# A change to a kernel

A Trainium2 kernel in raw Bass. Each change is traced through the code before it is run; then its result is given, and at the end why.

## The inputs

The reference program's inputs, by name, type and shape:

~~~text
x: float32 [64, 256, 256]
ctx_768: float32 [64, 120, 192]
L0_xattn_Wq: float32 [256, 256]
L0_xattn_Wk: float32 [192, 256]
L0_xattn_Wv: float32 [192, 256]
L0_xattn_Wo: float32 [256, 256]
L0_xattn_bo: float32 [256]
L0_ffn_ln1_g: float32 [256]
L0_ffn_ln1_b: float32 [256]
L0_ffn_w1: float32 [1024, 256]
L0_ffn_b1: float32 [1024]
L0_ffn_ln2_g: float32 [1024]
L0_ffn_ln2_b: float32 [1024]
L0_ffn_w2: float32 [256, 1024]
L0_ffn_b2: float32 [256]
~~~

## The kernel

This version passes the check below. Parts that the changes do not touch are left out, as marked.

~~~python
from contextlib import ExitStack
import numpy as np
import concourse.bass as bass
from concourse import mybir
P = 128
ALU = mybir.AluOpType
ACT = mybir.ActivationFunctionType
AX = mybir.AxisListType
F32 = mybir.dt.float32
F16 = mybir.dt.float16
BF16 = mybir.dt.bfloat16
HEADS = 8
LN_EPS = 1e-5
QMAX = 127.0
CLIP = 1e-5
MAGIC = 12582912.0
def live(b, n):
    return not isinstance(b, int) or 0 <= b < n
def after(eng, sem, count):
    if not (isinstance(count, int) and count <= 0):
        eng.wait_ge(sem, count)
def steps(eng, first, last, skew_first, skew_last, body, unroll=2, aside={}):
# ... lines 23 to 34 left out
def xattn_ffn(nc, x, ctx_kv, wq, wk, wv, wo, bo, ln1_g, ln1_b, w1, b1, ln2_g, ln2_b, w2, b2, out):
    NB, ROWS, D = x.shape
    _, KV, DC = ctx_kv.shape
    F = w1.shape[0]
    T = ROWS // P
    C = D // P
    CP = DC // 2
    FC = F // P
    HD = D // HEADS
    HC = HEADS // C
    SCALE = float(HD) ** -0.5
    TERMS = 3 * HD
    STACK = TERMS + 2
    NBIAS = 6
    with ExitStack() as ctx:
        def sb(name, shape, dt=F32, scope=ctx):
            return scope.enter_context(nc.sbuf_tensor(name, shape, dt))
        def sem(name):
            return ctx.enter_context(nc.semaphore(name))
        banks = ctx.enter_context(nc.psum_tensor("banks", [P, 8, 512], F32))
# ... lines 55 to 61 left out
        SR = 32 // (C * T)
# ... lines 63 to 216 left out
        def left(b):
            return min(b, NB) if isinstance(b, int) else b
        N_CONST = 6 + C * T
        with nc.Block() as block:
            @block.sync
            def _(sp):
                for dst, src in (
                    (wk_sb[:, :, :], wk.rearrange("(c p) n -> p c n", p=CP)),
                    (wq_sb[:, :, :], wq.rearrange("(c p) n -> p c n", p=P)),
                    (wv_sb[:, :, :], wv.rearrange("(c p) n -> p c n", p=CP)),
                    (wo_sb[:, :, :], wo.rearrange("(c p) n -> p c n", p=P)),
                    (bo_bc[:, :], bo.rearrange("(a n) -> a n", a=1).to_broadcast([P, D])),
                ):
                    sp.dma_start(dst, src).then_inc(s_load, 16)
                def load_ffn_weights():
                    for dst, src in (
                        (w1_raw[:, :, :], w1.rearrange("(c p) n -> p c n", p=P)),
                        (w2_raw[:, :, :], w2.rearrange("(c p) n -> p c n", p=P)),
                        (b1_row[:, :], b1.rearrange("(a n) -> a n", a=1)),
                    ):
                        sp.dma_start(dst, src).then_inc(w_load, 16)
                    for dst, src in ((g1_bc, ln1_g), (b1n_bc, ln1_b), (b2_bc, b2)):
                        n = src.shape[0]
                        sp.dma_start(dst[:, :], src.rearrange("(a n) -> a n", a=1).to_broadcast([P, n])).then_inc(rows_load, 16)
                def place_bias():
                    sp.wait_ge(s_b1, 4)
                    for n, part in enumerate((0, 1, 2, 0, 1, 0)):
                        sp.dma_start(bias_mov[n:n + 1, :], b1_part[0:1, part, :]).then_inc(bias_load, 16)
                aside = {-4: load_ffn_weights, 3: place_bias}
                def restack(b, p):
                    sp.wait_ge(qlo_done, b + 1)
                    for n, (q, k) in enumerate(((0, 2), (1, 2), (0, 3))):
                        for j in range(HC):
                            sp.dma_start(stack[HD * n:HD * n + HD, p, :, j, :, :],
                                         parts[HD * j:HD * j + HD, p, q:k + 1:k - q, :, :]).then_inc(stacked[p], 16)
                def step(i, n):
                    p = n % 2
                    b = i - 2
                    if live(b, NB):
                        sp.wait_ge(h_centred, b + 1)
                        sp.dma_start(out[b].rearrange("(t p) n -> p t n", p=P), xr[:, p, :, :]).then_inc(x1_stored[p], 16)
                    if live(i + 2, NB):
                        restack(i + 2, p)
                    if live(i, NB):
                        after(sp, x1_stored[p], (i - p) * 8)
                        sp.dma_start(xr[:, p, :, :], x[i].rearrange("(t p) n -> p t n", p=P)).then_inc(xr_loaded[p], 16)
                    b = i + 4
                    if live(b, NB):
                        after(sp, ctxt_ps, b - 1)
                        sp.dma_start(ctx_in[:, p, :], ctx_kv[b]).then_inc(ctx_loaded[p], 16)
                sp.wait_ge(stack_ready, 4)
                steps(sp, A0, A1, L0, L1, step, 4, aside)
                for p in range(2):
                    sp.wait_ge(x1_stored[p], NB * 8)
                sp.wait_ge(bias_load, 16 * NBIAS)
            @block.gpsimd
            def _(pool):
# ... lines 274 to 286 left out
                def spreading():
                    pool.memset(spread[:, :, :], 0.0).then_inc(s_spread, 1)
                    n = 1
                    for c in range(C * T):
                        for j in range(HC):
                            pool.wait_ge(s_spread, n)
                            v = spread[:, c, 32 * j:32 * j + 32]
                            pool.affine_select(out=v, in_=v, compare_op=ALU.not_equal, fill=1.0,
                                               base=-(32 * j + SR * c), pattern=[[0, 32]],
                                               channel_multiplier=1).then_inc(s_spread, 1)
                            n += 1
                    pool.wait_ge(s_load, 16 * 5)
                def mean_weight():
                    pool.wait_ge(s_prep, 6)
                aside = {-5: identities, -3: spreading, 1: mean_weight}
                def load(b, p):
                    after(pool, xn_done, b - 1)
                    pool.dma_start(x_in[:, p, :, :], x[b].rearrange("(t p) n -> p t n", p=P)).then_inc(x_loaded[p], 16)
                def step(i, n):
                    p, q = n % 2, 1 - n % 2
                    b = i - 1
                    if live(b, NB):
                        pool.wait_ge(xr_loaded[q], (b - q) * 8 + 16)
                        for t in range(T):
                            last = pool.tensor_tensor(xr[:, q, t, :], xr[:, q, t, :], bo_bc[:, :], ALU.add)
                        last.then_inc(xr_done, 1)
                    if live(i + 5, NB):
                        load(i + 5, 1 - p)
                    b = i + 4
                    if live(b, NB):
                        pool.wait_ge(stats_done, b + 1)
                        pool.tensor_tensor(x_r[:, p, :], x_ve[:, p, :], neg_half[:, 0:T], ALU.pow).then_inc(pool_chain, 1)
                        after(pool, xt_ps, b - 1)
                        pool.wait_ge(pool_chain, b + 1)
                    c = i - 3
                    if live(c, NB):
                        after(pool, bias_kept, c - 1)
                        pool.wait_ge(h_scales, c + 1)
                        pool.tensor_tensor(h_qs[:, q, :], h_inv[:, q, :], q_max[:, :], ALU.mult)
                        pool.tensor_tensor(h_a[:, q, :], h_inv[:, q, :], inv_dq1[:, 0:1].to_broadcast([P, T]), ALU.mult).then_inc(split_chain, 1)
                    if live(b, NB):
                        for t in range(T):
                            last = pool.tensor_scalar(xn[:, p, t, :], x_in[:, p, t, :], x_nm[:, p, t:t + 1],
                                                      x_r[:, p, t:t + 1], ALU.add, ALU.mult)
                        last.then_inc(xn_done, 1)
                    b = i - 3
                    if live(b, NB):
                        pool.wait_ge(split_chain, b * 5 + 1)
                        pool.tensor_tensor(bias_p[:, q, :, 0:3], h_a[:, q, :].unsqueeze(2).to_broadcast([P, T, 3]),
                                           ones[:, 0:3 * T].rearrange("p (t n) -> p t n", t=T), ALU.mult).then_inc(split_chain, 1)
                        for t in range(T):
                            last = pool.tensor_scalar(h[:, q, t, :], h[:, q, t, :], h_qs[:, q, t:t + 1], MAGIC,
                                                      ALU.mult, ALU.add)
                        last.then_inc(hq_done, 1)
                        pool.wait_ge(split_chain, b * 5 + 2)
                        pool.tensor_tensor(h_res[:, q, :], h_a[:, q, :], bias_p[:, q, :, 0], ALU.subtract).then_inc(split_chain, 1)
                        pool.wait_ge(split_chain, b * 5 + 3)
                        pool.tensor_tensor(bias_p[:, q, :, 3:5], h_res[:, q, :].unsqueeze(2).to_broadcast([P, T, 2]),
                                           ones[:, 0:2 * T].rearrange("p (t n) -> p t n", t=T), ALU.mult).then_inc(split_chain, 1)
                        pool.wait_ge(split_chain, b * 5 + 4)
                        pool.tensor_tensor(h_res2[:, q, :], h_res[:, q, :], bias_p[:, q, :, 3], ALU.subtract).then_inc(split_chain, 1)
                        pool.wait_ge(split_chain, b * 5 + 5)
                        pool.tensor_tensor(bias_p[:, q, :, 5], h_res2[:, q, :], ones[:, 0:T], ALU.mult).then_inc(bias_done, 1)
                    b = i - 1
                    if live(b, NB):
                        pool.wait_ge(x1_norm, b + 1)
                        pool.tensor_tensor(f_r1[:, q, :], f_ve[:, q, :], neg_half[:, 0:T], ALU.pow).then_inc(f_chain, 1)
                        pool.wait_ge(f_chain, b * 6 + 1)
                        pool.tensor_tensor(f_sq[:, q, :], f_r1[:, q, :], f_r1[:, q, :], ALU.mult).then_inc(f_chain, 1)
                        pool.wait_ge(f_chain, b * 6 + 2)
                        pool.tensor_tensor(f_v2[:, q, :], f_sq[:, q, :], f_mv[:, q, :, 1], ALU.mult).then_inc(f_chain, 1)
                        pool.wait_ge(f_chain, b * 6 + 3)
                        pool.tensor_tensor(f_e2[:, q, :], f_v2[:, q, :], eps_t[:, :], ALU.add).then_inc(f_chain, 1)
                        pool.wait_ge(f_chain, b * 6 + 4)
                        pool.tensor_tensor(f_r2[:, q, :], f_e2[:, q, :], neg_half[:, 0:T], ALU.pow).then_inc(f_chain, 1)
                        pool.wait_ge(f_chain, b * 6 + 5)
                        pool.tensor_tensor(f_r[:, q, :], f_r1[:, q, :], f_r2[:, q, :], ALU.mult).then_inc(f_chain, 1)
                steps(pool, A0, A1, L0, L1, step, 4, aside)
            @block.vector
            def _(dve):
# ... lines 367 to 371 left out
                def fixed_rows():
                    for p in range(2):
                        dve.memset(stack[:, p, 1, :, :, :], 1.0).then_inc(stack_ready, 1)
                        dve.memset(parts[:, p, 2:4, :, KV:ROWS], 0.0).then_inc(stack_ready, 1)
                def magnitudes():
                    dve.wait_ge(w_load, 16 * 3)
                    for m, w in enumerate((w1_raw, w2_raw)):
                        dve.tensor_reduce(w_abs[:, m:m + 1], w[:, :, :], AX.XY, ALU.add,
                                          apply_absolute_value=True).then_inc(s_prep, 1)
                def ternary(m, w, wt):
                    dve.tensor_scalar(w[:, :, :], w[:, :, :], w_inv[:, m:m + 1], MAGIC, ALU.mult, ALU.add).then_inc(s_prep, 1)
                    dve.wait_ge(s_prep, 7 + 3 * m)
                    dve.tensor_scalar(w[:, :, :], w[:, :, :], MAGIC, 1.0, ALU.subtract, ALU.min).then_inc(s_prep, 1)
                    dve.wait_ge(s_prep, 8 + 3 * m)
                    dve.tensor_scalar(wt[:, :, :], w[:, :, :], -1.0, None, ALU.max).then_inc(s_prep, 1)
                def mean_magnitude():
                    rows()
                    dve.wait_ge(s_wtr, 1)
                    dve.tensor_scalar(w_mean[:, :], pair_b[:, 0, 0:2], 1.0 / (F * D), CLIP, ALU.mult, ALU.max).then_inc(s_prep, 1)
                    dve.wait_ge(s_prep, 3)
                    dve.reciprocal(w_inv[:, :], w_mean[:, :]).then_inc(s_prep, 1)
                    dve.tensor_scalar(dq_w[:, :], w_mean[:, :], 1.0 / QMAX, None, ALU.mult).then_inc(s_prep, 1)
                    dve.wait_ge(s_prep, 5)
                    dve.tensor_scalar(inv_dq1[:, :], w_inv[:, 0:1], QMAX, None, ALU.mult).then_inc(s_prep, 1)
                def first_weight():
                    ternary(0, w1_raw, w1_q)
                def second_weight():
                    ternary(1, w2_raw, w2_q)
                def rows():
                    dve.wait_ge(rows_load, 16 * 3)
                    dve.wait_ge(s_const, N_CONST)
                def split_bias():
                    dve.tensor_copy(b1_part[:, 0, :], b1_row[:, :]).then_inc(s_b1, 1)
                    dve.wait_ge(s_b1, 1)
                    dve.tensor_tensor(b1_res[:, :], b1_row[:, :], b1_part[:, 0, :], ALU.subtract).then_inc(s_b1, 1)
                    dve.wait_ge(s_b1, 2)
                    dve.tensor_copy(b1_part[:, 1, :], b1_res[:, :]).then_inc(s_b1, 1)
                    dve.wait_ge(s_b1, 3)
                    dve.tensor_tensor(b1_part[:, 2, :], b1_res[:, :], b1_part[:, 1, :], ALU.subtract).then_inc(s_b1, 1)
                aside = {-5: fixed_rows, -2: magnitudes, -1: mean_magnitude, 0: first_weight, 1: second_weight, 2: split_bias}
                def step(i, n):
                    p, q = n % 2, 1 - n % 2
                    def negated_max(b, q, t):
                        dve.wait_ge(max_ps, b * T + t + 1)
                        dve.tensor_reduce(neg_max[:, q, t, :].rearrange("p (h g) -> p g h", g=C),
                                          s_p[:, :, 0:HC * KV].rearrange("p g (h k) -> p g h k", h=HC),
                                          AX.X, ALU.max, negate=True).then_inc(max_done, 1)
# ... lines 419 to 443 left out
                    if live(b, NB):
                        dve.wait_ge(aggr_done, b + 1)
                        dve.tensor_scalar(x_nm[:, p, :], x_mv[:, p, :, 0], -1.0, None, ALU.mult)
                        dve.tensor_scalar(x_ve[:, p, :], x_mv[:, p, :, 1], LN_EPS, None, ALU.add).then_inc(stats_done, 1)
                    c = i - 2
                    if live(c, NB):
                        dve.wait_ge(h_centred, c + 1)
                        dve.wait_ge(f_chain, c * 6 + 6)
                        for t in range(T):
                            last = dve.scalar_tensor_tensor(out=h[:, p, t, :], in0=h[:, p, t, :],
                                                            scalar=f_r[:, p, t:t + 1], in1=b1n_bc[:, :],
                                                            op0=ALU.mult, op1=ALU.add)
                        last.then_inc(h_chain, 1)
                    if live(i + 1, NB):
                        negated_max(i + 1, q, 0)
                    b = i - 1
                    if live(b, NB):
                        dve.wait_ge(xr_done, b + 1)
                        dve.wait_ge(y_ps, b + 1)
                        for t in range(T):
                            last = dve.tensor_tensor(xr[:, q, t, :], y_p[:, t, :], xr[:, q, t, :], ALU.add)
                        last.then_inc(x1_done, 1)
                    b = i + 1
# ... lines 467 to 484 left out
                    if live(i, NB):
# ... lines 486 to 488 left out
                        dve.wait_ge(spread_ps, i + 1)
                        dve.tensor_tensor(o_t[:, p, :, :], spread_p, o_t[:, p, :, :], ALU.mult).then_inc(on_done, 1)
                    if live(b, NB):
                        if not live(i, NB):
# ... lines 493 to 500 left out
                    if live(b, NB):
                        dve.wait_ge(x1_chain, b + 1)
                        dve.tensor_scalar(f_ve[:, q, :], f_mv[:, q, :, 1], LN_EPS, None, ALU.add).then_inc(x1_norm, 1)
                    if live(c, NB):
                        dve.wait_ge(h_chain, c * 3 + 2)
                        dve.tensor_scalar(h_clip[:, p, :], h_max[:, p, :], CLIP, None, ALU.max).then_inc(h_chain, 1)
                    if live(b, NB):
                        after(dve, hq_cast, b - 1)
                        for t in range(T):
                            last = dve.scalar_tensor_tensor(out=h[:, q, t, :], in0=xr[:, q, t, :],
                                                            scalar=f_mv[:, q, t, 0:1], in1=g1_bc[:, :],
                                                            op0=ALU.subtract, op1=ALU.mult)
                        last.then_inc(h_centred, 1)
                    b = i - 3
                    if live(b, NB):
                        dve.wait_ge(bias_done, b + 1)
                        dve.tensor_tensor(bias_row[:, b, :, :], bias_p[:, q, :, :],
                                          ones[:, 0:T * NBIAS].rearrange("p (t n) -> p t n", t=T), ALU.mult).then_inc(bias_kept, 1)
                    if live(c, NB):
                        dve.wait_ge(h_chain, c * 3 + 3)
                        dve.reciprocal(h_inv[:, p, :], h_clip[:, p, :]).then_inc(h_scales, 1)
                        dve.tensor_tensor(h_dq[:, c, :], h_clip[:, p, :], dq_w[:, 0:1].to_broadcast([P, T]), ALU.mult)
                steps(dve, A0, A1, L0, L1, step, 4, aside)
            @block.scalar
            def _(act):
                def place_weights():
                    for n in range(1, C + 3):
                        act.wait_ge(s_wtr, n + 1)
                        t = (w1_t[:, n - 1, :] if n <= C else
                             w2_t[:, 4 * (n - C - 1):4 * (n - C), :].rearrange("p f n -> p (f n)"))
                        act.activation(t, pair_b[:, n % 2, :].bitcast(BF16), ACT.Copy).then_inc(s_wcp, 1)
                aside = {NB: place_weights}
                def exps(b, p, units):
                    for u in units:
                        if u == 0:
                            after(act, o_ps, b - 1)
                        act.wait_ge(sc_ps, b * 4 + u + 1)
                        act.activation(probs[:, p, 2 * u:2 * u + 2, :],
                                       sc_p[0:KV, u % 2, :].rearrange("p (h n) -> p h n", h=2),
                                       ACT.Exp, scale=SCALE).then_inc(probs_done, 1)
                def step(i, n):
                    p, q = n % 2, 1 - n % 2
                    b = i + 2
                    if live(b, NB):
                        after(act, stacked[p], (b - p) * 96)
                        act.wait_ge(k_ps, b + 1)
                        act.activation(parts[:, p, 2, :, 0:KV], k_p, ACT.Copy).then_inc(khi_done, 1)
                        act.wait_ge(q_ps, b + 1)
                        act.activation(parts[:, p, 0, :, :], q_p, ACT.Copy).then_inc(qhi_done, 1)
                    if live(i, NB):
                        exps(i, p, (0, 1, 2, 3))
                    if live(i, NB):
                        after(act, y_ps, i - 1)
                        act.wait_ge(ov_ps, i + 1)
                        act.activation(o_t[:, p, :, :], o_p, ACT.Copy).then_inc(ot_done, 1)
                    b = i + 3
                    if live(b, NB):
                        act.wait_ge(ctxt_ps, b + 1)
                        act.activation(ctx_t[:, q, :, :], ctxt_p, ACT.Copy).then_inc(ctxt_done, 1)
                        act.wait_ge(xt_ps, b + 1)
                        act.activation(xt[:, q, :, :], xt_p, ACT.Copy).then_inc(xt_done, 1)
                    b = i + 2
                    if live(b, NB):
                        act.wait_ge(v_ps, b + 1)
                        act.activation(v_sb[:, p, :], v_p, ACT.Copy).then_inc(v_done, 1)
                    b = i + 1
                    if live(b, NB):
                        after(act, sc_ps, 4 * (b - 1))
                        after(act, nm_stacked[q], (b - q) * 8)
                        act.wait_ge(nmt_ps, b + 1)
                        act.activation(nm_t[:, q, :], nmt_p, ACT.Copy).then_inc(nmt_done, 1)
                        act.wait_ge(nmt_done, b + 1)
                        act.dma_start(stack[TERMS:STACK, q, 0, :, :, :], nm_t[:, q, :]).then_inc(nm_stacked[q], 16)
                    b = i - 3
                    if live(b, NB):
                        act.wait_ge(hq_done, b + 1)
                        act.activation(hq[:, b, :, :], h[:, q, :, :], ACT.Copy, bias=-MAGIC).then_inc(hq_cast, 1)
                steps(act, A0, A1, L0, L1, step, 4, aside)
            @block.tensor
            def _(pe):
                def scores(b, p, units):
                    for u in units:
                        if u == 0:
                            pe.wait_ge(nm_stacked[p], (b - p) * 8 + 16)
                            after(pe, ot_done, b)
                        after(pe, probs_done, b * 4 + u - 1)
                        for n in range(2):
                            h = 2 * u + n
                            last = pe.matmul(sc_p[0:KV, u % 2, n * ROWS:(n + 1) * ROWS],
                                             stack[:, p, 1, h % HC, h // HC, 0:KV], stack[:, p, 0, h % HC, h // HC, :],
                                             start=True, stop=True)
                        last.then_inc(sc_ps, 1)
                def maxima(b, p, t):
                    if t == 0:
                        after(pe, nmt_done, b)
                        pe.wait_ge(stacked[p], (b - p) * 96 + 192)
                    after(pe, max_done, b * T + t)
                    for h in range(HEADS):
                        last = pe.matmul(s_p[:, h // HC, (h % HC) * KV:(h % HC + 1) * KV],
                                         stack[0:TERMS, p, 0, h % HC, h // HC, t * P:(t + 1) * P],
                                         stack[0:TERMS, p, 1, h % HC, h // HC, 0:KV], start=True, stop=True)
                    last.then_inc(max_ps, 1)
                pe.wait_ge(s_id, 6)
                pe.wait_ge(s_load, 16 * 5)
                def sum_magnitudes():
                    pe.wait_ge(s_prep, 2)
                    pe.wait_ge(s_const, N_CONST)
                    pe.matmul(pair_b[:, 0, 0:2], ones[:, :], w_abs[:, :], start=True, stop=True).then_inc(s_wtr, 1)
                def turn_first():
                    pe.wait_ge(s_prep, 9)
                    for c in range(C):
                        for f in range(FC):
                            mm = pe.transpose(pair_b[:, (c + 1) % 2, 64 * f:64 * f + 64].bitcast(BF16),
                                              w1_q[:, f, c * P:(c + 1) * P], ident_b[:, :])
                        mm.then_inc(s_wtr, 1)
                def turn_second():
                    pe.wait_ge(s_prep, 12)
                    for g in range(2):
                        n = C + 1 + g
                        pe.wait_ge(s_wcp, n - 2)
                        for f in range(4):
                            for c in range(C):
                                o = 64 * (2 * f + c)
                                mm = pe.transpose(pair_b[:, n % 2, o:o + 64].bitcast(BF16),
                                                  w2_q[:, c, (4 * g + f) * P:(4 * g + f + 1) * P], ident_b[:, :])
                        mm.then_inc(s_wtr, 1)
                def last_constants():
                    pe.wait_ge(stack_ready, 4)
                    pe.wait_ge(s_spread, 1 + C * T * HC)
                def before_scores():
                    sum_magnitudes()
                    last_constants()
                    pe.wait_ge(s_prep, 3)
                def turn_weights():
                    turn_first()
                    turn_second()
                aside = {-1: before_scores, NB: turn_weights}
                def step(i, n):
                    p, q = n % 2, 1 - n % 2
                    def project(t):
                        if t == 0:
                            after(pe, xt_done, left(i + 3))
                            pe.wait_ge(on_done, i)
                        for c in range(C):
                            last = pe.matmul(y_p[:, t, :], o_t[:, q, c, t * P:(t + 1) * P],
                                             wo_sb[:, c, :], start=(c == 0), stop=(c == C - 1))
                        if t == T - 1:
                            last.then_inc(y_ps, 1)
                    def query(b, m):
                        if m == 0:
                            after(pe, qlo_done, b)
                            pe.wait_ge(xt_done, b + 1)
                        for c in range(C):
                            last = pe.matmul(q_p[:, m, :], wq_sb[:, c, m * P:(m + 1) * P],
                                             xt[:, q, c, :], start=(c == 0), stop=(c == C - 1))
                        if m == C - 1:
                            last.then_inc(q_ps, 1)
                    if live(i - 1, NB):
                        project(0)
                    if live(i, NB):
                        scores(i, p, (0, 1))
                    if live(i - 1, NB):
                        project(1)
                    if live(i, NB):
                        scores(i, p, (2, 3))
                    if live(i + 1, NB):
                        maxima(i + 1, q, 0)
                    if live(i, NB):
                        pe.wait_ge(v_done, i + 1)
                        for c in range(C):
                            pe.wait_ge(probs_done, i * 4 + 3 + c)
                            for j in range(HC):
                                h = HC * c + j
                                last = pe.matmul(o_p[32 * j:32 * j + 32, c, :], v_sb[:, p, h * HD:(h + 1) * HD],
                                                 probs[:, p, h, :], start=True, stop=True, skip_group_check=True)
                        last.then_inc(ov_ps, 1)
                        for c in range(C):
                            for t in range(T):
                                for j in range(HC):
                                    last = pe.matmul(sum_p[32 * j:32 * j + 32, :], sum_sel[0:KV, c * T + t, :],
                                                     probs[:, p, HC * c + j, t * P:(t + 1) * P],
                                                     start=(c == 0 and t == 0), stop=(c == C - 1 and t == T - 1),
                                                     skip_group_check=True)
                        last.then_inc(o_ps, 1)
                    if live(i + 1, NB):
                        maxima(i + 1, q, 1)
                    b = i + 3
                    if live(b, NB):
                        after(pe, v_done, b - 1)
                        pe.wait_ge(ctx_loaded[q], (b - q) * 8 + 16)
                        for c in range(2):
                            last = pe.transpose(ctxt_p[:, c, :], ctx_in[:, q, c * CP:(c + 1) * CP],
                                                ident[0:KV, 0:KV])
                        last.then_inc(ctxt_ps, 1)
                        pe.wait_ge(xn_done, b + 1)
                        after(pe, x1_done, b - 3)
                        for c in range(C):
                            for t in range(T):
                                last = pe.transpose(xt_p[:, c, t * P:(t + 1) * P],
                                                    xn[:, q, t, c * P:(c + 1) * P], ident[:, :])
                        last.then_inc(xt_ps, 1)
                    b = i + 2
                    if live(b, NB):
                        pe.wait_ge(ctxt_done, left(b + 2))
                        for c in range(2):
                            last = pe.matmul(v_p, ctx_t[:, p, c, :], wv_sb[:, c, :],
                                             start=(c == 0), stop=(c == 1))
                        last.then_inc(v_ps, 1)
                    b = i + 1
                    if live(b, NB):
                        pe.wait_ge(nm_done, b * 2 + 2)
                        for t in range(T):
                            last = pe.transpose(nmt_p[:, t * P:(t + 1) * P], nm_part[:, q, t, :], ident_h[:, :])
                        last.then_inc(nmt_ps, 1)
                    b = i + 3
                    if live(b, NB):
                        after(pe, klo_done, b)
                        pe.wait_ge(ctxt_done, b + 1)
                        for m in range(C):
                            for c in range(2):
                                last = pe.matmul(k_p[:, m, :], wk_sb[:, c, m * P:(m + 1) * P], ctx_t[:, q, c, :],
                                                 start=(c == 0), stop=(c == 1))
                        last.then_inc(k_ps, 1)
                    if live(i, NB):
                        pe.wait_ge(inv_done, i + 1)
                        for c in range(C):
                            for t in range(T):
                                last = pe.matmul(spread_p[:, c, t * P:(t + 1) * P], spread[:, c * T + t, :],
                                                 inv_sum[:, p, :], start=True, stop=True)
                        last.then_inc(spread_ps, 1)
                    if live(b, NB):
                        for m in range(C):
                            query(b, m)
                steps(pe, A0, A1, L0, L1, step, 4, aside)
        attn_mem.close()
        prep_mem.close()
        NT = NB * T
        g2_bc = sb("g2_bc", [P, F])
        b2n_bc = sb("b2n_bc", [P, F])
        bias_st = sb("bias_st", [NBIAS, 2, P], BF16)
        h_t = sb("h_t", [P, 2, C, P], BF16)
        g = sb("g", [P, 2, F])
        g_sum = sb("g_sum", [P, 2])
        g_nm = sb("g_nm", [P, 2])
        g_dev = sb("g_dev", [P, 2, F], BF16)
        g_ssq = sb("g_ssq", [P, 2])
        g_var = sb("g_var", [P, 2])
        g_ve = sb("g_ve", [P, 2])
        g_r = sb("g_r", [P, 2])
        gn = sb("gn", [P, 4, F])
        g_max = sb("g_max", [P, 2])
        g_clip = sb("g_clip", [P, 2])
        g_inv = sb("g_inv", [P, 2])
        g_qs = sb("g_qs", [P, 2])
        g_dq = sb("g_dq", [P, 4])
        g_t = sb("g_t", [P, 2, FC, P], BF16)
        res = sb("res", [P, 2, D])
        gains_loaded = sem("gains_loaded")
        ht_ps = sem("ht_ps")
        ht_done = sem("ht_done")
        u_ps = sem("u_ps")
        gelu_done = sem("gelu_done")
        gnm_done = sem("gnm_done")
        ssq_done = sem("ssq_done")
        gr_chain = sem("gr_chain")
        gr_done = sem("gr_done")
        g_centred = sem("g_centred")
        g_chain = sem("g_chain")
        g_scales = sem("g_scales")
        gdq_done = sem("gdq_done")
        gqs_done = sem("gqs_done")
        gq_done = sem("gq_done")
        res_done = sem("res_done")
        gt_ps = sem("gt_ps")
        gt_done = sem("gt_done")
        y2_ps = sem("y2_ps")
        out_done = sem("out_done")
        stored = [sem(f"stored{p}") for p in range(2)]
        gt_p = banks[:, 0:2, :].rearrange("p g (f n) -> p (g f) n", n=P)
        y2_p = bank[2][:, 0:D]
        ht_p = bank[3][:, 0:C * P // 2].bitcast(BF16).rearrange("p (c n) -> p c n", c=C)
        biast_p = bank[3][0:NBIAS, 512 - P:512]
        u_p = [pair_a.rearrange("p a n -> p (a n)"), pair_b.rearrange("p a n -> p (a n)")]
        out_rows = out.rearrange("b (t p) n -> (b t) p n", p=P)
        A0, A1, L0, L1 = -4, NT + 3, 8, NT - 4
        with nc.Block() as block:
            @block.sync
            def _(sp):
                for dst, src in ((g2_bc, ln2_g), (b2n_bc, ln2_b)):
                    sp.dma_start(dst[:, :], src.rearrange("(a n) -> a n", a=1).to_broadcast([P, F])).then_inc(gains_loaded, 16)
                def step(j, n):
                    q = 1 - n % 2
                    if live(j - 3, NT):
                        sp.wait_ge(out_done, j - 2)
                        sp.dma_start(out_rows[j - 3], res[:, q, :]).then_inc(stored[q], 16)
                    b = j - 1
                    if live(b, NT):
                        after(sp, stored[q], (b - q) * 8)
                        sp.dma_start(res[:, q, :], out_rows[b]).then_inc(res_loaded[q], 16)
                steps(sp, A0, A1, L0, L1, step, 8)
                for p in range(2):
                    sp.wait_ge(stored[p], NT * 8)
            @block.gpsimd
            def _(pool):
                def step(j, n):
                    p, q = n % 2, 1 - n % 2
                    r = n % 4
                    b = j + 2
                    if live(b, NT):
                        after(pool, g_centred, b - 1)
                        pool.wait_ge(gelu_done, b + 1)
                        pool.tensor_tensor(g_nm[:, p:p + 1], g_sum[:, p:p + 1], neg_inv_f[:, 0:1], ALU.mult).then_inc(gnm_done, 1)
                    if live(b, NT):
                        after(pool, g_chain, j * 3 + 1)
                        pool.wait_ge(ssq_done, b + 1)
                        pool.tensor_tensor(g_var[:, p:p + 1], g_ssq[:, p:p + 1], inv_f3[:, 0:1], ALU.mult).then_inc(gr_chain, 1)
                        pool.wait_ge(gr_chain, b * 2 + 1)
                        pool.tensor_tensor(g_ve[:, p:p + 1], g_var[:, p:p + 1], eps_t[:, 0:1], ALU.add).then_inc(gr_chain, 1)
                        pool.wait_ge(gr_chain, b * 2 + 2)
                        pool.tensor_tensor(g_r[:, p:p + 1], g_ve[:, p:p + 1], neg_half[:, 0:1], ALU.pow).then_inc(gr_done, 1)
                    b = j - 2
                    if live(b, NT):
                        pool.wait_ge(res_loaded[p], (b - p) * 8 + 16)
                        pool.tensor_tensor(res[:, p, :], res[:, p, :], b2_bc[:, :], ALU.add).then_inc(res_done, 1)
                    if live(j, NT):
                        pool.wait_ge(g_scales, j + 1)
                        pool.tensor_tensor(g_qs[:, p:p + 1], g_inv[:, p:p + 1], q_max[:, 0:1], ALU.mult).then_inc(gqs_done, 1)
                        pool.wait_ge(gqs_done, j + 1)
                        pool.tensor_tensor(g_dq[:, r:r + 1], g_clip[:, p:p + 1], dq_w[:, 1:2], ALU.mult).then_inc(gdq_done, 1)
                        pool.tensor_scalar(gn[:, r, :], gn[:, r, :], g_qs[:, p:p + 1], MAGIC,
                                           ALU.mult, ALU.add).then_inc(gq_done, 1)
                steps(pool, A0, A1, L0, L1, step, 8)
            @block.vector
            def _(dve):
                dve.wait_ge(gains_loaded, 32)
                def step(j, n):
                    p, q = n % 2, 1 - n % 2
                    r, r1 = n % 4, (n + 1) % 4
                    if live(j, NT):
                        dve.wait_ge(g_centred, j + 1)
                        dve.wait_ge(gr_done, j + 1)
                        dve.scalar_tensor_tensor(out=gn[:, r, :], in0=gn[:, r, :], scalar=g_r[:, p:p + 1],
                                                 in1=b2n_bc[:, :], op0=ALU.mult, op1=ALU.add).then_inc(g_chain, 1)
                    if live(j - 3, NT):
                        dve.wait_ge(res_done, j - 2)
                        dve.wait_ge(gdq_done, j - 2)
                        dve.wait_ge(y2_ps, j - 2)
                        dve.scalar_tensor_tensor(out=res[:, q, :], in0=y2_p, scalar=g_dq[:, r1:r1 + 1],
                                                 in1=res[:, q, :], op0=ALU.mult, op1=ALU.add).then_inc(out_done, 1)
                    if live(j, NT):
                        dve.wait_ge(g_chain, j * 3 + 1)
                        dve.tensor_reduce(g_max[:, p:p + 1], gn[:, r, :], AX.X, ALU.max,
                                          apply_absolute_value=True).then_inc(g_chain, 1)
                    if live(j + 1, NT):
                        after(dve, gt_ps, j - 2)
                        dve.wait_ge(gnm_done, j + 2)
                        dve.scalar_tensor_tensor(out=gn[:, r1, :], in0=g[:, q, :], scalar=g_nm[:, q:q + 1],
                                                 in1=g2_bc[:, :], op0=ALU.add, op1=ALU.mult).then_inc(g_centred, 1)
                    if live(j, NT):
                        dve.wait_ge(g_chain, j * 3 + 2)
                        dve.tensor_scalar(g_clip[:, p:p + 1], g_max[:, p:p + 1], CLIP, None, ALU.max).then_inc(g_chain, 1)
                        dve.wait_ge(g_chain, j * 3 + 3)
                        dve.reciprocal(g_inv[:, p:p + 1], g_clip[:, p:p + 1]).then_inc(g_scales, 1)
                steps(dve, A0, A1, L0, L1, step, 8)
            @block.scalar
            def _(act):
                def step(j, n):
                    p, q = n % 2, 1 - n % 2
                    b = j + 2
                    if live(b, NT):
                        after(act, g_centred, b - 1)
                        act.wait_ge(u_ps, b + 1)
                        act.activation(g[:, p, :], u_p[p], ACT.Gelu, scale=h_dq_rows[:, b, :],
                                       accum_out=g_sum[:, p:p + 1]).then_inc(gelu_done, 1)
                    b = j - 2
                    if live(b, NT):
                        act.wait_ge(gt_ps, b + 1)
                        after(act, y2_ps, b - 1)
                        act.activation(g_t[:, p, :, :], gt_p, ACT.Copy, bias=-MAGIC).then_inc(gt_done, 1)
                    b = j + 2
                    if live(b, NT):
                        act.wait_ge(gelu_done, b + 1)
                        after(act, gr_chain, (b - 2) * 2 + 1)
                        act.activation(g_dev[:, p, :], g[:, p, :], ACT.Square, scale=-float(F),
                                       bias=g_sum[:, p:p + 1], accum_out=g_ssq[:, p:p + 1]).then_inc(ssq_done, 1)
                    b = j + 4
                    if live(b, NT):
                        act.wait_ge(ht_ps, b + 1)
                        after(act, u_ps, b - 1)
                        act.activation(h_t[:, p, :, :], ht_p, ACT.Copy)
                        act.activation(bias_st[:, p, :], biast_p, ACT.Copy).then_inc(ht_done, 1)
                steps(act, A0, A1, L0, L1, step, 8)
            @block.tensor
            def _(pe):
                def step(j, n):
                    p, q = n % 2, 1 - n % 2
                    r2 = (n - 2) % 4
                    b = j - 2
                    if live(b, NT):
                        pe.wait_ge(gq_done, b + 1)
                        after(pe, gt_done, b)
                        for f in range(FC):
                            last = pe.transpose(gt_p[:, f, :], gn[:, r2, f * P:(f + 1) * P], ident[:, :])
                        last.then_inc(gt_ps, 1)
                    b = j + 4
                    if live(b, NT):
                        after(pe, ht_done, b)
                        for c in range(C):
                            pe.transpose(ht_p[:, c, :], hq_rows[:, b, c * P:(c + 1) * P], ident_b[:, :])
                        pe.matmul(biast_p, bias_rows[:, b, :], ident_b[:, :], start=True, stop=True).then_inc(ht_ps, 1)
                    b = j + 3
                    if live(b, NT):
                        pe.wait_ge(ht_done, b + 1)
                        after(pe, gelu_done, b - 1)
                        for n in range(F // 512):
                            cols = slice(n * 512, (n + 1) * 512)
                            for c in range(C):
                                pe.matmul(u_p[q][:, cols], h_t[:, q, c, :], w1_t[:, c, cols],
                                          start=(c == 0), stop=False)
                            last = pe.matmul(u_p[q][:, cols], bias_st[:, q, :], bias_mov[:, cols],
                                             start=False, stop=True)
                        last.then_inc(u_ps, 1)
                    b = j - 2
                    if live(b, NT):
                        pe.wait_ge(gt_done, b + 1)
                        after(pe, out_done, b)
                        for f in range(FC):
                            last = pe.matmul(y2_p, g_t[:, p, f, :], w2_t[:, f, :],
                                             start=(f == 0), stop=(f == FC - 1))
                        last.then_inc(y2_ps, 1)
                steps(pe, A0, A1, L0, L1, step, 8)
INS = ["x", "ctx_768", "L0_xattn_Wq", "L0_xattn_Wk", "L0_xattn_Wv", "L0_xattn_Wo", "L0_xattn_bo",
       "L0_ffn_ln1_g", "L0_ffn_ln1_b", "L0_ffn_w1", "L0_ffn_b1", "L0_ffn_ln2_g", "L0_ffn_ln2_b",
       "L0_ffn_w2", "L0_ffn_b2"]
def kernel(**inputs):
    import concourse.bacc as bacc
    from concourse.bass_utils import run_bass_kernel_spmd
    nc = bacc.Bacc("TRN2", target_bir_lowering=False, num_devices=1)
    arrays, args = {}, []
    for name in INS:
        a = np.ascontiguousarray(inputs[name])
        arrays[f"in_{name}"] = a
        args.append(nc.dram_tensor(f"in_{name}", a.shape, mybir.dt.from_np(a.dtype), kind="ExternalInput").ap())
    out = nc.dram_tensor("out", inputs["x"].shape, F32, kind="ExternalOutput").ap()
    xattn_ffn(nc, *args, out)
    r = run_bass_kernel_spmd(nc, [arrays], core_ids=[0])
    return r.results[0]["out"]
~~~

## The check

Each version is built for the chip and then run in the instruction-level simulator with its race detector on. The run must end, and the outputs must be finite and agree with the reference within bounds. A version can fail by a data race, a semaphore race, a deadlock, NaN or inf, wrong values, a read of memory that it has not written, or a refusal by the build. The simulator fills memory that was never written with NaN and refuses most reads of bytes that still belong to an earlier tile.

## Change 1, to the kernel above

~~~diff
--- before.py
+++ after.py
@@ -754,6 +754,7 @@
         g_qs = sb("g_qs", [P, 2])
         g_dq = sb("g_dq", [P, 4])
         g_t = sb("g_t", [P, 2, FC, P], BF16)
+        y2 = sb("y2", [P, 2, D])
         res = sb("res", [P, 2, D])
         gains_loaded = sem("gains_loaded")
         ht_ps = sem("ht_ps")
@@ -774,6 +775,7 @@
         gt_ps = sem("gt_ps")
         gt_done = sem("gt_done")
         y2_ps = sem("y2_ps")
+        y2_done = sem("y2_done")
         out_done = sem("out_done")
         stored = [sem(f"stored{p}") for p in range(2)]
         gt_p = banks[:, 0:2, :].rearrange("p g (f n) -> p (g f) n", n=P)
@@ -818,6 +820,11 @@
                         pool.tensor_tensor(g_ve[:, p:p + 1], g_var[:, p:p + 1], eps_t[:, 0:1], ALU.add).then_inc(gr_chain, 1)
                         pool.wait_ge(gr_chain, b * 2 + 2)
                         pool.tensor_tensor(g_r[:, p:p + 1], g_ve[:, p:p + 1], neg_half[:, 0:1], ALU.pow).then_inc(gr_done, 1)
+                    b = j - 3
+                    if live(b, NT):
+                        pool.wait_ge(y2_done, b + 1)
+                        pool.wait_ge(res_done, b + 1)
+                        pool.tensor_tensor(res[:, q, :], res[:, q, :], y2[:, q, :], ALU.add).then_inc(out_done, 1)
                     b = j - 2
                     if live(b, NT):
                         pool.wait_ge(res_loaded[p], (b - p) * 8 + 16)
@@ -841,12 +848,6 @@
                         dve.wait_ge(gr_done, j + 1)
                         dve.scalar_tensor_tensor(out=gn[:, r, :], in0=gn[:, r, :], scalar=g_r[:, p:p + 1],
                                                  in1=b2n_bc[:, :], op0=ALU.mult, op1=ALU.add).then_inc(g_chain, 1)
-                    if live(j - 3, NT):
-                        dve.wait_ge(res_done, j - 2)
-                        dve.wait_ge(gdq_done, j - 2)
-                        dve.wait_ge(y2_ps, j - 2)
-                        dve.scalar_tensor_tensor(out=res[:, q, :], in0=y2_p, scalar=g_dq[:, r1:r1 + 1],
-                                                 in1=res[:, q, :], op0=ALU.mult, op1=ALU.add).then_inc(out_done, 1)
                     if live(j, NT):
                         dve.wait_ge(g_chain, j * 3 + 1)
                         dve.tensor_reduce(g_max[:, p:p + 1], gn[:, r, :], AX.X, ALU.max,
@@ -857,6 +858,7 @@
                         dve.scalar_tensor_tensor(out=gn[:, r1, :], in0=g[:, q, :], scalar=g_nm[:, q:q + 1],
                                                  in1=g2_bc[:, :], op0=ALU.add, op1=ALU.mult).then_inc(g_centred, 1)
                     if live(j, NT):
+                        after(dve, gdq_done, j - 1)
                         dve.wait_ge(g_chain, j * 3 + 2)
                         dve.tensor_scalar(g_clip[:, p:p + 1], g_max[:, p:p + 1], CLIP, None, ALU.max).then_inc(g_chain, 1)
                         dve.wait_ge(g_chain, j * 3 + 3)
@@ -866,12 +868,19 @@
             def _(act):
                 def step(j, n):
                     p, q = n % 2, 1 - n % 2
+                    r1 = (n + 1) % 4
                     b = j + 2
                     if live(b, NT):
                         after(act, g_centred, b - 1)
                         act.wait_ge(u_ps, b + 1)
                         act.activation(g[:, p, :], u_p[p], ACT.Gelu, scale=h_dq_rows[:, b, :],
                                        accum_out=g_sum[:, p:p + 1]).then_inc(gelu_done, 1)
+                    b = j - 3
+                    if live(b, NT):
+                        act.wait_ge(y2_ps, b + 1)
+                        act.wait_ge(gdq_done, b + 1)
+                        after(act, out_done, b - 1)
+                        act.activation(y2[:, q, :], y2_p, ACT.Copy, scale=g_dq[:, r1:r1 + 1]).then_inc(y2_done, 1)
                     b = j - 2
                     if live(b, NT):
                         act.wait_ge(gt_ps, b + 1)
@@ -923,7 +932,7 @@
                     b = j - 2
                     if live(b, NT):
                         pe.wait_ge(gt_done, b + 1)
-                        after(pe, out_done, b)
+                        after(pe, y2_done, b)
                         for f in range(FC):
                             last = pe.matmul(y2_p, g_t[:, p, f, :], w2_t[:, f, :],
                                              start=(f == 0), stop=(f == FC - 1))
~~~

### Trace

1. The diff, hunk by hunk.
 - Hunk 1 adds SBUF `y2` `[P, 2, D]` fp32 ahead of `res`.
 - Hunk 2 adds semaphore `y2_done`.
 - Hunk 3 (Pool): adds `b = j - 3`, waits `y2_done` and `res_done`, adds `y2[:, q, :]` into `res[:, q, :]`, increments `out_done`.
 - Hunk 4 (DVE): removes the `scalar_tensor_tensor` on `y2_p` with its waits on `res_done`, `gdq_done`, `y2_ps`.
 - Hunk 5 (DVE): adds `after(dve, gdq_done, j - 1)` before `g_clip`.
 - Hunk 6 (ACT): adds `r1`, and for `b = j - 3` a scaled Copy of `y2_p` into `y2[:, q, :]`, waiting on `y2_ps`, `gdq_done`, `out_done`.
 - Hunk 7 (PE): the wait before the `y2_p` matmuls goes from `out_done` to `y2_done`, same count `b`.

2. Space and names. `turn_second` covers `w2_q[:, c, ...]` for c in C at column offset 64*(2f+c), with two groups of four, which gives C = 2, D = 256 and FC = 8. `y2` costs 2*256*4 = 2048 bytes per partition. Growth is small, and the full total cannot be formed from the printed lines. Growth aside, one semaphore is added out of the 256 on the core, of which some are reserved. `y2` and the moved `res` reuse attention memory only inside the second `nc.Block()`, the same placement as the other phase-two buffers.

3. Operand legality. Does ACT have access to everything? Its input `y2_p = bank[2][:, 0:D]` is PSUM, its output is SBUF, its scale is a `[P,1]` fp32 pointer; the Trainium skill's ScalarE page gives `func(scale * in + bias)` with a per-partition pointer scale. The Gelu call already passes a pointer scale, though not with Copy; the ScalarE tables page notes that ids 4, 128 and 129 get special Prelu / Copy / Reciprocal operand handling, without stating a ban on a pointer scale. That leaves a small residual doubt. Pool's new add reads only SBUF, so the ban on PSUM for that engine does not bite.

4. Values. Before: `res = y2_p * g_dq + res`. After: `y2 = y2_p * g_dq`, then `res = res + y2`. The slot is `r1 = (n + 1) % 4`, equal to (n-3)%4; Pool wrote it as `r = n % 4` for that row three steps earlier. For j = 3: r1 = 0, row 0, written at j = 0. For j = 10: r1 = 3, row 7, slot 3. The values match.

5. First read of `g_dq` and `y2_p`. ACT at j = 3, b = 0 waits `y2_ps >= 1` and `gdq_done >= 1`. `y2_ps` 1 comes from PE at j = 2; `gdq_done` 1 from Pool at j = 0. At j = NT+2, b = NT-1, both waits are NT. The producers are complete before the read.

6. Overwrite of `g_dq`. Can Pool at step j overwrite slot j%4 while ACT still reads row j-4? Earlier in that step Pool has passed `pool.wait_ge(y2_done, b + 1)` with b+1 = j-2, so rows up to j-4 and j-3 have been read. For j < 4 the slots are new. That wait closes it.

7. Overwrite of `y2`. ACT writes row b into parity q after `out_done >= b - 1`, meaning rows 0..b-2 are added; row b-2 held that slot. For b = 0 and 1 the wait is skipped and the slots are fresh. For b = 2 the wait is 1, which is row 0. Pool reads `y2` only after `y2_done >= b + 1`. Both directions are ordered.

8. PSUM bank 2. PE row b writes after `after(pe, y2_done, b)`, so ACT has finished reading row b-1. ACT reads after `y2_ps >= b + 1`. DVE no longer touches the bank. `ht_p` and `biast_p` are in bank 3 and `gt_p` in banks 0 and 1, so no engine pair meets in bank 2. Parity q on ACT, Pool and SP agrees with rows j-3 and j-1.

9. `res`. Pool added `b2_bc` for row j-3 at step j-1 and bumped `res_done` to j-2; the new code waits `res_done >= b + 1 = j - 2`. The increment comes from the same queue one step earlier, so it cannot block, and it waits for completion across the Q7 cores. SP stores after `out_done >= j - 2`, which Pool now raises at completion, and the reload of `res[:, q, :]` waits `stored[q]`. Pool's later add in step j uses the other parity p. The buffer is safe.

10. Waits lost on DVE. The old `gdq_done >= j - 2` covered rows to j-3. What protects `g_clip[:, p]` from Pool's read of row j-2? The new wait asks j-1, covering row j-2 exactly: at j = 2 it asks 1, row 0. Pool reads `g_inv` into `g_qs` and waits `gqs_done >= j + 1` before issuing the `g_dq` multiply, so `gdq_done` also covers `g_inv`. `gn[:, r1, :]` is still guarded by `after(dve, gt_ps, j - 2)`: at j = 3, slot 0, the wait is 1, so PE has transposed row 0, after Pool's quantising write through `gq_done`. `g_max` is read and written only by DVE, with `g_chain` waits. `g_nm` and `g` are guarded by Pool and ACT waits on `g_centred`. Nothing else leaned on the removed lines.

11. Does a cycle appear? Step j on ACT: Gelu needs `u_ps` j+3, from PE step j-1, and `g_centred` j+1, from DVE step j-1. The new Copy needs `y2_ps` j-2, from PE step j-1; `gdq_done` j-2, from Pool step j-3; `out_done` j-4, from Pool step j-2. Then the `gt_p` copy needs `gt_ps` j-1, from early PE step j, whose `gq_done` j-1 comes from Pool step j-2. PE's last part of step j needs `y2_done` j-2 and `gt_done` j-1, both from ACT step j. ACT never waits on that last part in step j.

12. Pool step j needs `ssq_done` j+3, from ACT step j, and `g_chain` 3j+1, from DVE's first instruction in step j, which needs `gr_done` j+1 from Pool step j-1. Its new add needs `y2_done` j-2 from ACT step j, whose sources are step 11's. DVE's new wait needs Pool step j-2. SP step j needs `out_done` from Pool step j, while Pool's `res_loaded` comes from SP step j-1. Every edge points to an earlier step or an earlier place in the same step.

13. Edges of the loop. At j = 3 the first `y2` chain is PE j = 2, ACT j = 3, Pool j = 3. At j = NT+1 ACT does row NT-2 before the `gt_p` copy of row NT-1; PE then waits `y2_done` NT-1, which is met. At j = NT+2 ACT and Pool finish row NT-1 and SP stores it. `steps` is partly left out, but the removed DVE block ran over the same range. In the printed loop bounds, j from 8 below NT-4 keeps `j - 3` live.

14. Semaphores. `y2_done` has one incrementer, ACT; `out_done` has one, Pool, replacing DVE. Both count up in row order on in-order engine queues, so no wait can be met by another row's increment.

15. Forecast: a pass. The riskiest new access is the reuse of `g_clip`, closed by `after(dve, gdq_done, j - 1)`, with `y2` reuse next, closed by `after(act, out_done, b - 1)`. The remaining doubt is a build rule on Copy with a pointer scale, or space that cannot be summed.

Verdict before the run: it passes the check (chance of passing: 90 in 100).

### Result

The version passed the check.

## Why change 1 passed

A near version failed with a data race:

~~~text
RaceCondition: Single-core race (core 0)
WRITE(g_clip) without proper synchronization with prior op READ(g_clip) which is Pool instruction #2513, but this WRITE is only synchronized with Pool instructions through #2509.
Prior Instruction I-5543 :  PL TensorTensor wait:S[gqs_done]>=126 out=[dt.float32@g_dq_set+1:[[4, 128], [1, 1]]] in=[dt.float32@g_clip_set+1:[[2, 128], [1, 1]], dt.float32@dq_w_set+1:[[2, 128], [1, 1]]] op=AluOpType.mult  update:S[gdq_done]++1
[cut]
~~~

From that version to this one:

~~~diff
--- before.py
+++ after.py
@@ -859,4 +859,5 @@
                                                  in1=g2_bc[:, :], op0=ALU.add, op1=ALU.mult).then_inc(g_centred, 1)
                     if live(j, NT):
+                        after(dve, gdq_done, j - 1)
                         dve.wait_ge(g_chain, j * 3 + 2)
                         dve.tensor_scalar(g_clip[:, p:p + 1], g_max[:, p:p + 1], CLIP, None, ALU.max).then_inc(g_chain, 1)
~~~

The riskiest spot was the reuse of `g_clip[:, p:p + 1]`. Pool reads row j-2 from it in the `g_dq` multiply, and DVE overwrites it for row j. `after(dve, gdq_done, j - 1)` waits for exactly that read.

In the kernel before the change, the removed `dve.wait_ge(gdq_done, j - 2)` reached only row j-3. The removed `dve.wait_ge(res_done, j - 2)` protected row j-2: Pool raises that count in step j-1, behind step j-2's multiply in its queue.

The near version differs only by lacking the new wait. Its message names the read with `S[gqs_done]>=126`, which is row 125, so the write is likely row 127. There DVE still has `dve.wait_ge(gr_done, j + 1)`, whose Pool `g_r` instruction for row 127 stands just ahead of step 125's remaining work. Counting compute instructions back from #2513 (`g_qs`, the `b2_bc` add, the new `y2` add, then `g_r`) gives #2509, the message's limit.

On other steps `dve.wait_ge(gnm_done, j + 2)` reaches past the read, but it sits under `live(j + 1, NT)`. Row 127 is therefore likely the last.

The deciding rule, from the message, is that an overwrite must be synchronized with the prior read on another engine.

The trace in hindsight. Step 10 decided it: the new wait "asks j-1, covering row j-2 exactly". It did not say that `res_done`, not `gdq_done`, had covered that row before.

Step 12 is false in "`gr_done` j+1 from Pool step j-1": Pool uses `b = j + 2`, so row j's `gr_done` comes from step j-2. The absence of a cycle still stands.

Step 4 rests on the left-out body of `steps` for how n follows j, and step 13 for the range of j. The pass settles step 3's doubt about Copy with a pointer scale, and step 2's space doubt, for the build and simulator; a chip run is not run.

To carry over. When a consumer moves to another engine, list what each of its removed waits ordered, including earlier work on the producer's queue. Check the last iteration, where guarded waits such as the one on `gnm_done` drop out.
